# A change to a kernel

A Trainium2 kernel in Tile. Each change is traced through the code before it is run; then its result is given, and at the end why.

## The inputs

From the reference program:

~~~python
kernel_name = 'mk_macaron_d1_jaxref_r4_6a38c8'
~~~

The reference program's inputs, by name, type and shape:

~~~text
L0_attn_resid: float32 [2, 1024, 1024]
L0_attn_Wq: float32 [1024, 1024]
L0_attn_Wk: float32 [1024, 256]
L0_attn_Wv: float32 [1024, 256]
L0_attn_Wo: float32 [1024, 1024]
L0_ffn_gate_w: float32 [8, 1024]
L0_ffn_base_w: float32 [1024, 1024]
L0_ffn_base_b: float32 [1024]
L0_ffn_lora_A: float32 [8, 16, 1024]
L0_ffn_lora_B: float32 [8, 1024, 16]
~~~

## The kernel

This version passes the check below.

~~~python
from collections import deque
from contextlib import ExitStack
import concourse.bass as bass
import concourse.tile as tile
from concourse import bass_isa, mybir
from concourse.masks import make_identity
from concourse._compat import with_exitstack
FP = mybir.dt.float32
FPR = mybir.dt.float32r
HP = mybir.dt.float16
I32 = mybir.dt.int32
AF = mybir.ActivationFunctionType
ALU = mybir.AluOpType
AX = mybir.AxisListType
B, T, D = 2, 1024, 1024
NH, NKV, DH, GRP = 32, 8, 32, 4
E, R = 8, 16
P = 128
KB = D // P
NT = B * T // P
TPB = T // P
EPS = 1e-5
XS = 1024.0
MROW = 32768.0
NEG = 57344.0
LN_PSHIFT = 9.704060527839234
LOOK = 2
SKEW = 2
@with_exitstack
def kernel_body(
    ctx: ExitStack,
    tc: tile.TileContext,
    x_in: bass.AP,
    wb_in: bass.AP,
    a_in: bass.AP,
    g_in: bass.AP,
    lb_in: bass.AP,
    bias_in: bass.AP,
    wq_in: bass.AP,
    wk_in: bass.AP,
    wv_in: bass.AP,
    wo_in: bass.AP,
    cos_in: bass.AP,
    sin_in: bass.AP,
    out: bass.AP,
):
    nc = tc.nc
    xf = x_in.rearrange("b t d -> (b t) d")
    of = out.rearrange("b t d -> (b t) d")
    const = ctx.enter_context(tc.tile_pool(name="const", bufs=1))
    wres = ctx.enter_context(tc.tile_pool(name="wres", bufs=1))
    small = ctx.enter_context(tc.tile_pool(name="small", bufs=3))
    xp = ctx.enter_context(tc.tile_pool(name="xp", bufs=5))
    fpool = ctx.enter_context(tc.tile_pool(name="f32", bufs=2))
    hlp = ctx.enter_context(tc.tile_pool(name="hl", bufs=2))
    tp = ctx.enter_context(tc.tile_pool(name="tp", bufs=4))
    dram = ctx.enter_context(tc.tile_pool(name="dram", bufs=1, space=bass.MemoryType.DRAM))
    p_dense = ctx.enter_context(tc.tile_pool(name="p_dense", bufs=2, space=bass.MemoryType.PSUM))
    p_misc = ctx.enter_context(tc.tile_pool(name="p_misc", bufs=1, space=bass.MemoryType.PSUM))
    ident = const.tile([P, P], FP)
    make_identity(nc, ident)
    negid = const.tile([P, P], HP)
    nc.gpsimd.tensor_scalar(negid, ident, NEG, 0.0, ALU.mult, ALU.add)
    cmask = const.tile([P, GRP, P], HP)
    nc.gpsimd.memset(cmask, 0.0)
    nc.gpsimd.affine_select(
        out=cmask, in_=cmask, compare_op=ALU.is_ge, fill=-NEG, base=0,
        pattern=[[0, GRP], [-1, P]], channel_multiplier=1,
    )
    tri = const.tile([P, E, E], FP)
    nc.gpsimd.memset(tri, 1.0)
    nc.gpsimd.affine_select(
        out=tri, in_=tri, compare_op=ALU.is_gt, fill=0.0, base=0,
        pattern=[[1, E], [-1, E]], channel_multiplier=0,
    )
    mhalf = const.tile([P, 1], FP)
    nc.gpsimd.memset(mhalf, -0.5)
    pshift = const.tile([P, 1], FP)
    nc.gpsimd.memset(pshift, LN_PSHIFT)
    cosT = const.tile([P, TPB, DH], FP)
    sinT = const.tile([P, TPB, DH], FP)
    bb = const.tile([P, D], FP)
    xts, Ts = {}, {}
    def load_x(t):
        xt = xp.tile([P, D], FP, name="xt")
        nc.sync.dma_start(out=xt, in_=xf[bass.ts(t, P), :])
        xts[t] = xt
    load_x(0)
    wb = wres.tile([P, 2, 2, KB, 512], HP)
    ag = wres.tile([P, 2, KB, P + E], HP)
    lbh = wres.tile([P, D], FPR)
    lbl = wres.tile([P, D], FPR)
    wstr = dram.tile([5, 2, P, 2, KB // 2, 512], HP)
    def pow2(ap, name):
        am = small.tile([P, 1], FP, name="am")
        nc.vector.tensor_reduce(am, ap, AX.XY, ALU.max, apply_absolute_value=True)
        ar = small.tile([P, 1], FP, name="ar")
        nc.gpsimd.partition_all_reduce(ar, am, P, bass_isa.ReduceOp.max)
        e = small.tile([P, 1], FP, name="e")
        nc.vector.tensor_scalar(e.bitcast(I32), ar.bitcast(I32), 0x7F800000, None, ALU.bitwise_and)
        nc.vector.tensor_scalar(e, e, 2.0**-60, 2.0**100, ALU.max, ALU.min)
        s = const.tile([P, 1], FP, name="s_" + name)
        nc.vector.reciprocal(s, e)
        nc.vector.tensor_scalar(s, s, 16384.0, None, ALU.mult)
        inv = const.tile([P, 1], FP, name="i_" + name)
        nc.vector.tensor_scalar(inv, e, 1.0 / 16384.0, None, ALU.mult)
        return s, inv
    S, INV = {}, {}
    stage_ctx = ExitStack()
    stg = stage_ctx.enter_context(tc.tile_pool(name="stg", bufs=3))
    spl = stage_ctx.enter_context(tc.tile_pool(name="spl", bufs=2))
    def stage_load(src_list):
        st = stg.tile([P, KB, 512], FP, name="st")
        for dst0, src in src_list:
            n = src.shape[1]
            nc.sync.dma_start(
                out=st[:, :, dst0 : dst0 + n], in_=src.rearrange("(k p) n -> p k n", p=P)
            )
        return st
    def split(hi, lo, src, s, eng):
        if eng == 0:
            nc.scalar.activation(hi, src, AF.Copy, scale=s)
        else:
            nc.gpsimd.tensor_scalar(hi, src, s, None, ALU.mult)
        nc.vector.scalar_tensor_tensor(lo, src, s, hi, ALU.mult, ALU.subtract)
    for n in range(2):
        st = stage_load([(0, wb_in[:, bass.ts(n, 512)])])
        S["b", n], INV["b", n] = pow2(st, f"b{n}")
        for k in range(KB):
            split(wb[:, n, 0, k, :], wb[:, n, 1, k, :], st[:, k, :], S["b", n], k % 2)
        if n == 0:
            st = stage_load([(0, a_in), (P, g_in)])
            sv = st[:, :, 0 : P + E]
            S["a"], INV["a"] = pow2(sv, "a")
            split(ag[:, 0], ag[:, 1], sv, S["a"], 0)
    st = stg.tile([P, D], FP, name="st")
    nc.sync.dma_start(out=st, in_=lb_in)
    for n in range(2):
        c = bass.ts(n, 512)
        nc.scalar.activation(lbh[:, c], st[:, c], AF.Copy, scale=S["b", n])
        nc.vector.scalar_tensor_tensor(
            lbl[:, c], st[:, c], S["b", n], lbh[:, c].bitcast(FP), ALU.mult, ALU.subtract
        )
    nc.sync.dma_start(out=bb, in_=bias_in.partition_broadcast(P))
    nc.gpsimd.tensor_scalar(bb, bb, 0.5, 0.0, ALU.mult, ALU.add)
    uf = []
    for n in range(2):
        u = const.tile([P, 1], FP, name=f"uf{n}")
        nc.vector.tensor_scalar(u, INV["b", n], 0.5 / XS, None, ALU.mult)
        uf.append(u)
    cg = const.tile([P, 1], FP)
    nc.vector.tensor_scalar(cg, INV["a"], 1.0 / XS, None, ALU.mult)
    inva2 = const.tile([P, 1], FP)
    nc.vector.tensor_scalar(inva2, INV["a"], 2.0, None, ALU.mult)
    def prep_stream(ci, srcs, parts):
        st = stage_load(srcs)
        for name, c0, c1 in parts:
            S[name], INV[name] = pow2(st[:, :, c0:c1], "_".join(map(str, name)))
        for h in range(2):
            sp = spl.tile([P, 2, KB // 2, 512], HP, name="sp")
            for k in range(KB // 2):
                for name, c0, c1 in parts:
                    split(
                        sp[:, 0, k, c0:c1], sp[:, 1, k, c0:c1],
                        st[:, h * (KB // 2) + k, c0:c1], S[name], k % 2,
                    )
            nc.sync.dma_start(out=wstr[ci, h], in_=sp)
    def prep_rest():
        nc.sync.dma_start(out=cosT, in_=cos_in.rearrange("(i p) d -> p i d", p=P))
        nc.sync.dma_start(out=sinT, in_=sin_in.rearrange("(i p) d -> p i d", p=P))
        prep_stream(2, [(0, wk_in), (256, wv_in)], [(("k",), 0, 256), (("v",), 256, 512)])
        yield
        prep_stream(0, [(0, wq_in[:, 0:512])], [(("q", 0), 0, 512)])
        yield
        prep_stream(1, [(0, wq_in[:, 512:1024])], [(("q", 1), 0, 512)])
        yield
        prep_stream(3, [(0, wo_in[:, 0:512])], [(("o", 0), 0, 512)])
        yield
        prep_stream(4, [(0, wo_in[:, 512:1024])], [(("o", 1), 0, 512)])
        for n in range(2):
            c = const.tile([P, 1], FP, name=f"cs{n}")
            nc.vector.scalar_tensor_tensor(
                c, INV["q", n], 2.0**26 / (DH**0.5), INV["k",], ALU.mult, ALU.mult
            )
            S["cs", n] = c
            u = const.tile([P, 1], FP, name=f"uo{n}")
            nc.vector.scalar_tensor_tensor(
                u, INV["v",], 1024.0, INV["o", n], ALU.mult, ALU.mult
            )
            S["uo", n] = u
        yield
    def split_transpose(src):
        hl = hlp.tile([P, 2 * D], HP, name="hl")
        nc.gpsimd.tensor_scalar(hl[:, 0:D], src, 1.0, 0.0, ALU.mult, ALU.add)
        nc.vector.tensor_tensor(hl[:, D : 2 * D], src, hl[:, 0:D], ALU.subtract)
        tt = tp.tile([P, 2 * KB, P], HP, name="tt")
        nc.sync.dma_start_transpose(out=tt, in_=hl)
        return tt
    def layernorm(xt):
        st = small.tile([P, 2, 6], FP, name="bst")
        for c in range(2):
            nc.vector.bn_stats(st[:, c, :], xt[:, bass.ts(c, 512)])
        mv = small.tile([P, 2], FP, name="mv")
        nc.vector.bn_aggr(mv, st.rearrange("p a b -> p (a b)"))
        ve = small.tile([P, 1], FP, name="ve")
        nc.gpsimd.tensor_scalar(ve, mv[:, 1:2], EPS, None, ALU.add)
        r = small.tile([P, 1], FP, name="r")
        nc.gpsimd.tensor_tensor(r, ve, mhalf, ALU.pow)
        n1 = small.tile([P, 1], FP, name="n1")
        nc.vector.scalar_tensor_tensor(n1, ve, r, r, ALU.mult, ALU.mult)
        nc.vector.tensor_scalar(n1, n1, -0.5 * XS, 1.5 * XS, ALU.mult, ALU.add)
        rs = small.tile([P, 1], FP, name="rs")
        nc.vector.tensor_tensor(rs, n1, r, ALU.mult)
        nb = small.tile([P, 1], FP, name="nb")
        nc.vector.scalar_tensor_tensor(nb, mv[:, 0:1], -1.0, rs, ALU.mult, ALU.mult)
        xn = fpool.tile([P, D], FP, name="xn")
        nc.scalar.activation(xn, xt, AF.Identity, bias=nb, scale=rs)
        return split_transpose(xn)
    def dense(ps, tt, wsel, n=512, last=True):
        for k in range(KB):
            wh, wl = wsel(k)
            th, tl = tt[:, k, :], tt[:, KB + k, :]
            nc.tensor.matmul(ps, lhsT=th, rhs=wh, start=(k == 0), stop=False)
            nc.tensor.matmul(ps, lhsT=th, rhs=wl, start=False, stop=False)
            nc.tensor.matmul(ps, lhsT=tl, rhs=wh, start=False, stop=(last and k == KB - 1))
            if k % 2 == 1:
                yield
    def dense_streamed(ps, tt, ci):
        halves = []
        for h in range(2):
            w = wsp.tile([P, 2, KB // 2, 512], HP, name="ws")
            nc.sync.dma_start(out=w, in_=wstr[ci, h])
            halves.append(w)
        def wsel(k):
            w = halves[k // (KB // 2)]
            return w[:, 0, k % (KB // 2), :], w[:, 1, k % (KB // 2), :]
        yield from dense(ps, tt, wsel)
    def ffn(xt, tt, done):
        psa = p_misc.tile([P, 512], FP, name="misc")
        yield from dense(psa[:, 0 : P + E], tt, lambda k: (ag[:, 0, k, :], ag[:, 1, k, :]))
        nc.gpsimd.tensor_tensor(xt, xt, bb, ALU.add)
        lg = small.tile([P, E], FP, name="lg")
        nc.scalar.activation(lg, psa[:, P : P + E], AF.Copy, scale=cg)
        nv = small.tile([P, 1], FP, name="nv")
        nc.vector.tensor_reduce(nv, lg, AX.X, ALU.max, negate=True)
        ex = small.tile([P, E], FP, name="ex")
        nc.scalar.activation(ex, lg, AF.Exp, bias=nv)
        fe = lg.unsqueeze(1).to_broadcast([P, E, E])
        ee = lg.unsqueeze(2).to_broadcast([P, E, E])
        gt = small.tile([P, E, E], FP, name="gt", bufs=1)
        eq = small.tile([P, E, E], FP, name="eq", bufs=1)
        nc.vector.tensor_tensor(gt, fe, ee, ALU.is_gt)
        nc.vector.tensor_tensor(eq, fe, ee, ALU.is_equal)
        nc.vector.tensor_tensor(eq, eq, tri, ALU.mult)
        nc.vector.tensor_tensor(gt, gt, eq, ALU.add)
        rk = small.tile([P, E], FP, name="rk")
        nc.vector.tensor_reduce(rk, gt, AX.X, ALU.add)
        nc.vector.scalar_tensor_tensor(ex, rk, 1.5, ex, ALU.is_lt, ALU.mult)
        sm = small.tile([P, 1], FP, name="sm")
        nc.vector.tensor_reduce(sm, ex, AX.X, ALU.add)
        nc.vector.reciprocal(sm, sm)
        nc.vector.tensor_scalar(ex, ex, sm, inva2, ALU.mult, ALU.mult)
        lw = small.tile([P, E, R], FP, name="lw", bufs=2)
        nc.vector.tensor_tensor(
            lw, psa[:, 0:P].rearrange("p (e r) -> p e r", r=R),
            ex.unsqueeze(2).to_broadcast([P, E, R]), ALU.mult,
        )
        psb = [None, None]
        lh = ll = None
        for n in range(2):
            ps = p_dense.tile([P, 512], FP, name="pd")
            psb[n] = ps
            yield from dense(
                ps, tt, lambda k: (wb[:, n, 0, k, :], wb[:, n, 1, k, :]), last=False
            )
            if n == 0:
                pst = p_misc.tile([P, 512], FP, name="misc")
                nc.tensor.transpose(pst[:, 0:P], lw.rearrange("p e r -> p (e r)"), ident)
                lh = small.tile([P, P], FPR, name="lh", bufs=2)
                ll = small.tile([P, P], FPR, name="ll", bufs=2)
                nc.scalar.copy(lh, pst[:, 0:P])
                nc.vector.tensor_tensor(ll, pst[:, 0:P], lh.bitcast(FP), ALU.subtract)
                yield
            c = bass.ts(n, 512)
            nc.tensor.matmul(ps, lhsT=lh, rhs=lbh[:, c], start=False, stop=False)
            nc.tensor.matmul(ps, lhsT=lh, rhs=lbl[:, c], start=False, stop=False)
            nc.tensor.matmul(ps, lhsT=ll, rhs=lbh[:, c], start=False, stop=True)
            nc.vector.scalar_tensor_tensor(xt[:, c], ps, uf[n], xt[:, c], ALU.mult, ALU.add)
            yield
        done()
    def stage_a1(t):
        tt = layernorm(xts[t])
        yield
        def done():
            Ts["x2", t] = layernorm(xts[t])
        yield from ffn(xts[t], tt, done)
        yield
    def rope(ps, n, nh, i):
        qs = rp.tile([P, 16, DH], FP, name="qs")[:, 0:nh, :]
        nc.scalar.activation(qs, ps.rearrange("p (h d) -> p h d", d=DH), AF.Copy, scale=2.0**-23)
        t1 = rp.tile([P, 16, DH], FP, name="t1")[:, 0:nh, :]
        t2 = rp.tile([P, 16, DH], FP, name="t2")[:, 0:nh, :]
        H = DH // 2
        nc.vector.tensor_tensor(
            t1, qs, cosT[:, i, :].unsqueeze(1).to_broadcast([P, nh, DH]), ALU.mult
        )
        nc.gpsimd.tensor_tensor(
            t2[:, :, 0:H], qs[:, :, H:DH],
            sinT[:, i, 0:H].unsqueeze(1).to_broadcast([P, nh, H]), ALU.mult,
        )
        nc.gpsimd.tensor_tensor(
            t2[:, :, H:DH], qs[:, :, 0:H],
            sinT[:, i, H:DH].unsqueeze(1).to_broadcast([P, nh, H]), ALU.mult,
        )
        nc.vector.tensor_tensor(t1, t1, t2, ALU.add)
        return t1
    KT, VA, QS, CTX, CT = {}, {}, {}, {}, {}
    def stage_a2(t):
        i = t % TPB
        tt = Ts.pop(("x2", t))
        ps = p_dense.tile([P, 512], FP, name="pd")
        yield from dense_streamed(ps, tt, 2)
        k1 = rope(ps[:, 0:256], 256, NKV, i)
        v32 = rp.tile([P, NKV, DH], FP, name="v32")
        nc.scalar.activation(
            v32, ps[:, 256:512].rearrange("p (g d) -> p g d", d=DH), AF.Copy, scale=2.0**-20
        )
        va = vp.tile([P, NKV, 2 * DH + 1], HP, name="va")
        nc.gpsimd.memset(va[:, :, DH : DH + 1], 1.0)
        nc.scalar.copy(va[:, :, 0:DH], v32)
        nc.vector.tensor_tensor(va[:, :, DH + 1 :], v32, va[:, :, 0:DH], ALU.subtract)
        VA[t] = va
        ks = kst
        nc.scalar.copy(ks[:, :, 0:DH], k1)
        nc.vector.tensor_tensor(ks[:, :, DH : 2 * DH], k1, ks[:, :, 0:DH], ALU.subtract)
        nc.vector.tensor_copy(ks[:, :, 2 * DH : 3 * DH], ks[:, :, 0:DH])
        kt = ktp.tile([P, NKV, P], HP, name="kt")
        nc.sync.dma_start_transpose(out=kt, in_=ks.rearrange("p g c -> p (g c)"))
        KT[t] = kt
        yield
        qs = qst[t % 2]
        QS[t] = qs
        for n in range(2):
            ps = p_dense.tile([P, 512], FP, name="pd")
            yield from dense_streamed(ps, tt, n)
            q1 = rope(ps, 512, 16, i)
            h = slice(n * 16, n * 16 + 16)
            nc.scalar.copy(qs[:, h, 0:DH], q1)
            nc.vector.tensor_tensor(qs[:, h, 2 * DH : 3 * DH], q1, qs[:, h, 0:DH], ALU.subtract)
            nc.vector.tensor_copy(qs[:, h, DH : 2 * DH], qs[:, h, 0:DH])
            yield
    def qt_load(t, g):
        q = qtp.tile([P, GRP, P], HP, name="qt")
        nc.sync.dma_start_transpose(
            out=q, in_=QS[t][:, g * GRP : (g + 1) * GRP, :].rearrange("p h c -> p (h c)")
        )
        return q
    def unit_s1(t, g):
        b0 = t - t % TPB
        L = t - b0 + 1
        q = qt_load(t, g)
        mx = small.tile([P, TPB, GRP], FP, name="mx")
        for j in range(L):
            ps = p_s1.tile([P, GRP, P], FP, name="s1")
            diag = j == L - 1
            for h in range(GRP):
                nc.tensor.matmul(
                    ps[:, h, :], lhsT=q[0 : 3 * DH, h, :], rhs=KT[b0 + j][0 : 3 * DH, g, :],
                    start=(not diag or h == 0), stop=not diag,
                )
            if diag:
                nc.tensor.matmul(
                    ps.rearrange("p h k -> p (h k)"), lhsT=negid,
                    rhs=cmask.rearrange("p h k -> p (h k)"), start=False, stop=True,
                )
            nc.vector.tensor_reduce(mx[:, j, :], ps, AX.X, ALU.max)
            yield
        if L > 1:
            m = small.tile([P, GRP], FP, name="m4")
            nc.vector.tensor_reduce(m, mx[:, 0:L, :].rearrange("p j h -> p h j"), AX.X, ALU.max)
        else:
            m = mx[:, 0, :]
        hs = slice(g * GRP, (g + 1) * GRP)
        mh = QS[t][:, hs, 3 * DH]
        ml = QS[t][:, hs, 3 * DH + 1]
        nc.vector.tensor_scalar(mh, m, 1.0 / MROW, None, ALU.mult)
        nc.vector.scalar_tensor_tensor(ml, m, 1.0 / MROW, mh, ALU.mult, ALU.subtract)
        Ts["q2", t, g] = qt_load(t, g)
    pend = deque()
    def av_step():
        t, g, j, L, ph, pl, av = pend.popleft()
        b0 = t - t % TPB
        va = VA[b0 + j]
        for h in range(GRP):
            nc.tensor.matmul(
                av[:, h, 0 : DH + 1], lhsT=pl[:, h, :], rhs=va[:, g, 0 : DH + 1],
                start=(j == 0 and h == 0), stop=False, skip_group_check=True,
            )
            nc.tensor.matmul(
                av[:, h, 0 : 2 * DH + 1], lhsT=ph[:, h, :], rhs=va[:, g, :],
                start=False, stop=(j == L - 1), skip_group_check=True,
            )
        if j == L - 1:
            o = pp.tile([P, GRP, 2 * DH + 1], FP, name="o", bufs=2)
            nc.scalar.copy(o, av[:, :, 0 : 2 * DH + 1])
            rc = small.tile([P, GRP], FP, name="rc")
            nc.vector.reciprocal(rc, o[:, :, DH])
            if t not in CTX:
                CTX[t] = fpool.tile([P, D], FP, name="xn")
            o2 = pp.tile([P, GRP, DH], FP, name="o2", bufs=2)
            nc.vector.tensor_tensor(o2, o[:, :, 0:DH], o[:, :, DH + 1 :], ALU.add)
            nc.vector.tensor_tensor(
                CTX[t][:, g * P : (g + 1) * P].rearrange("p (h d) -> p h d", d=DH),
                o2, rc.unsqueeze(2).to_broadcast([P, GRP, DH]), ALU.mult,
            )
            if g == NKV - 1:
                CT[t] = split_transpose(CTX.pop(t))
    def unit_s2(t, g):
        b0 = t - t % TPB
        L = t - b0 + 1
        q = Ts.pop(("q2", t, g))
        K = 3 * DH + 2
        cs = S["cs", g // 4]
        av = p_av.tile([P, GRP, P], FP, name="av")
        for j in range(L):
            ps = p_s2.tile([P, GRP, P], FP, name="s2")
            nc.tensor.matmul(
                ps.rearrange("p h k -> p (h k)"), lhsT=KT[b0 + j][0:K, g, :],
                rhs=q[0:K].rearrange("p h k -> p (h k)"), start=True, stop=True,
            )
            p32 = pp.tile([P, GRP, P], FP, name="p32", bufs=3)
            nc.scalar.activation(p32, ps, AF.Exp, bias=pshift, scale=cs)
            if j == L - 1:
                nc.gpsimd.affine_select(
                    out=p32, in_=p32, compare_op=ALU.is_ge, fill=0.0, base=0,
                    pattern=[[0, GRP], [1, P]], channel_multiplier=-1,
                )
            ph = pp.tile([P, GRP, P], HP, name="ph", bufs=3)
            pl = pp.tile([P, GRP, P], HP, name="pl", bufs=3)
            nc.gpsimd.tensor_scalar(ph, p32, 1.0, 0.0, ALU.mult, ALU.add)
            nc.vector.tensor_tensor(pl, p32, ph, ALU.subtract)
            pend.append((t, g, j, L, ph, pl, av))
            while len(pend) > SKEW:
                av_step()
            yield
    def stage_c1(t):
        tt = CT.pop(t)
        xt = xts[t]
        for n in range(2):
            ps = p_dense.tile([P, 512], FP, name="pd")
            yield from dense_streamed(ps, tt, 3 + n)
            c = bass.ts(n, 512)
            nc.vector.scalar_tensor_tensor(xt[:, c], ps, S["uo", n], xt[:, c], ALU.mult, ALU.add)
            yield
        Ts["x3", t] = layernorm(xt)
        yield
    def stage_c2(t):
        xt = xts[t]
        yield from ffn(xt, Ts.pop(("x3", t)), lambda: None)
        nc.sync.dma_start(out=of[bass.ts(t, P), :], in_=xt)
        xts.pop(t)
        yield
    def roundrobin(gens):
        gens = list(gens)
        while gens:
            for g in list(gens):
                try:
                    next(g)
                    yield
                except StopIteration:
                    gens.remove(g)
    load_x(1)
    for _ in roundrobin([stage_a1(0), prep_rest()]):
        pass
    stage_ctx.close()
    wsp = ctx.enter_context(tc.tile_pool(name="ws", bufs=3))
    rp = ctx.enter_context(tc.tile_pool(name="rp", bufs=1))
    ktp = ctx.enter_context(tc.tile_pool(name="kt", bufs=TPB + 1))
    vp = ctx.enter_context(tc.tile_pool(name="va", bufs=TPB + 1))
    qtp = ctx.enter_context(tc.tile_pool(name="qt", bufs=5))
    pp = ctx.enter_context(tc.tile_pool(name="pp", bufs=2))
    stat = ctx.enter_context(tc.tile_pool(name="stat", bufs=1))
    p_s1 = ctx.enter_context(tc.tile_pool(name="p_s1", bufs=2, space=bass.MemoryType.PSUM))
    p_s2 = ctx.enter_context(tc.tile_pool(name="p_s2", bufs=2, space=bass.MemoryType.PSUM))
    p_av = ctx.enter_context(tc.tile_pool(name="p_av", bufs=1, space=bass.MemoryType.PSUM))
    qst = [stat.tile([P, NH, P], HP, name=f"qst{j}") for j in range(2)]
    kst = stat.tile([P, NKV, P], HP)
    for j in range(2):
        nc.gpsimd.memset(qst[j][:, :, 3 * DH :], 0.0)
    nc.gpsimd.memset(kst[:, :, 3 * DH : 3 * DH + 2], -MROW)
    nc.gpsimd.memset(kst[:, :, 3 * DH + 2 :], 0.0)
    units = [(t, g) for t in range(NT) for g in range(NKV)]
    def step(t):
        if t + 3 < NT and t + 3 not in xts:
            load_x(t + 3)
        gens = []
        if 0 <= t + 1 < NT:
            gens.append(stage_a2(t + 1))
        if 0 <= t - 1 < NT:
            gens.append(stage_c1(t - 1))
        if 0 <= t + 2 < NT and t + 2 >= 1:
            gens.append(stage_a1(t + 2))
        if 0 <= t - 2 < NT:
            gens.append(stage_c2(t - 2))
        npieces = 14 * len(gens)
        dn = roundrobin(gens)
        if not 0 <= t < NT:
            for _ in dn:
                pass
            return
        L = t % TPB + 1
        nslots = L * NKV
        done = 0.0
        slot = 0
        for g in range(NKV):
            u = t * NKV + g + LOOK
            s1 = unit_s1(*units[u]) if u < len(units) else iter(())
            if u < len(units) and units[u][0] != t:
                for _ in dn:
                    pass
            for _ in unit_s2(t, g):
                next(s1, None)
                slot += 1
                while done < npieces * slot / nslots:
                    next(dn, None)
                    done += 1
            for _ in s1:
                pass
        while pend:
            av_step()
        for _ in dn:
            pass
    load_x(2)
    step(-1)
    for u in range(LOOK):
        for _ in unit_s1(*units[u]):
            pass
    for t in range(NT + 2):
        step(t)
_OUTS = [((2, 1024, 1024), "float32")]
def _rope_tables():
    import math
    import numpy as np
    f = np.float32
    idx = np.arange(0, DH, 2, dtype=f) / f(DH)
    freq = f(1.0 / (2.0 * math.pi)) * np.power(f(500000.0), -idx, dtype=f)
    factor, lo, hi, l0 = 32.0, 1.0, 4.0, 2048
    scaled = np.where(freq < f(lo / l0), freq / f(factor), freq)
    smooth = np.clip((f(l0) * freq - f(lo)) / f(hi - lo), f(0.0), f(1.0))
    mid = (f(1.0) - smooth) * (freq / f(factor)) + smooth * freq
    freq = np.where((freq >= f(lo / l0)) & (freq <= f(hi / l0)), mid, scaled)
    phase = (f(2.0 * math.pi) * np.arange(T, dtype=f))[:, None] * freq[None, :]
    cos, sin = np.cos(phase), np.sin(phase)
    return (
        np.ascontiguousarray(np.concatenate([cos, cos], axis=-1).astype(f)),
        np.ascontiguousarray(np.concatenate([-sin, sin], axis=-1).astype(f)),
    )
def kernel(**inputs):
    import numpy as _np
    import concourse.bacc as _bacc
    import concourse.tile as _tile
    from concourse import mybir as _mybir
    from concourse.bass_utils import run_bass_kernel_spmd as _run
    cos, sin = _rope_tables()
    lay = {
        "x": inputs["L0_attn_resid"],
        "wb": inputs["L0_ffn_base_w"].T,
        "la": inputs["L0_ffn_lora_A"].reshape(E * R, D).T,
        "gw": inputs["L0_ffn_gate_w"].T,
        "lb": inputs["L0_ffn_lora_B"].transpose(0, 2, 1).reshape(E * R, D),
        "bias": inputs["L0_ffn_base_b"],
        "wq": inputs["L0_attn_Wq"],
        "wk": inputs["L0_attn_Wk"],
        "wv": inputs["L0_attn_Wv"],
        "wo": inputs["L0_attn_Wo"],
        "cos": cos,
        "sin": sin,
    }
    nc = _bacc.Bacc("TRN2", target_bir_lowering=False, num_devices=1)
    arrays, args = {}, []
    for name, a in lay.items():
        a = _np.ascontiguousarray(a)
        arrays[f"in_{name}_dram"] = a
        args.append(nc.dram_tensor(f"in_{name}_dram", a.shape, _mybir.dt.from_np(a.dtype), kind="ExternalInput").ap())
    for i, (shape, dtype) in enumerate(_OUTS):
        dt = _mybir.dt.from_np(_np.dtype(dtype))
        args.append(nc.dram_tensor(f"out_{i}_dram", shape, dt, kind="ExternalOutput").ap())
    with _tile.TileContext(nc) as tc:
        kernel_body(tc, *args)
    r = _run(nc, [arrays], core_ids=[0])
    got = tuple(r.results[0][f"out_{i}_dram"] for i in range(len(_OUTS)))
    return got[0]
~~~

## The check

Each version is built for the chip and then run in the instruction-level simulator with its race detector on. The run must end, and the outputs must be finite and agree with the reference within bounds. A version can fail by a data race, a semaphore race, a deadlock, NaN or inf, wrong values, a read of memory that it has not written, or a refusal by the build. The simulator fills memory that was never written with NaN and refuses most reads of bytes that still belong to an earlier tile. Tile gives a tile its slot at its first write; tiles of one tag take their slots in the order in which the code first writes them, while other ready work may be reordered; a deadlock over slots is found when the kernel is built.

## Change 1, to the kernel above

~~~diff
--- before.py
+++ after.py
@@ -25,7 +25,8 @@
 NEG = 57344.0
 LN_PSHIFT = 9.704060527839234
 LOOK = 2
-SKEW = 2
+SKEW = 3
+POOL_PL = (1, 3)
 @with_exitstack
 def kernel_body(
     ctx: ExitStack,
@@ -57,15 +58,23 @@
     dram = ctx.enter_context(tc.tile_pool(name="dram", bufs=1, space=bass.MemoryType.DRAM))
     p_dense = ctx.enter_context(tc.tile_pool(name="p_dense", bufs=2, space=bass.MemoryType.PSUM))
     p_misc = ctx.enter_context(tc.tile_pool(name="p_misc", bufs=1, space=bass.MemoryType.PSUM))
+    wsp = ctx.enter_context(tc.tile_pool(name="ws", bufs=3))
+    rp = ctx.enter_context(tc.tile_pool(name="rp", bufs=1))
+    ktp = ctx.enter_context(tc.tile_pool(name="kt", bufs=TPB + 1))
+    vp = ctx.enter_context(tc.tile_pool(name="va", bufs=TPB + 1))
+    stat = ctx.enter_context(tc.tile_pool(name="stat", bufs=1))
+    p_s1 = ctx.enter_context(tc.tile_pool(name="p_s1", bufs=2, space=bass.MemoryType.PSUM))
+    p_s2 = ctx.enter_context(tc.tile_pool(name="p_s2", bufs=2, space=bass.MemoryType.PSUM))
+    p_av = ctx.enter_context(tc.tile_pool(name="p_av", bufs=1, space=bass.MemoryType.PSUM))
     ident = const.tile([P, P], FP)
     make_identity(nc, ident)
     negid = const.tile([P, P], HP)
     nc.gpsimd.tensor_scalar(negid, ident, NEG, 0.0, ALU.mult, ALU.add)
-    cmask = const.tile([P, GRP, P], HP)
+    cmask = const.tile([P, P], HP)
     nc.gpsimd.memset(cmask, 0.0)
     nc.gpsimd.affine_select(
         out=cmask, in_=cmask, compare_op=ALU.is_ge, fill=-NEG, base=0,
-        pattern=[[0, GRP], [-1, P]], channel_multiplier=1,
+        pattern=[[-1, P]], channel_multiplier=1,
     )
     tri = const.tile([P, E, E], FP)
     nc.gpsimd.memset(tri, 1.0)
@@ -80,6 +89,12 @@
     cosT = const.tile([P, TPB, DH], FP)
     sinT = const.tile([P, TPB, DH], FP)
     bb = const.tile([P, D], FP)
+    qst = [stat.tile([P, NH, P], HP, name=f"qst{j}") for j in range(2)]
+    kst = stat.tile([P, NKV, P], HP)
+    for j in range(2):
+        nc.gpsimd.memset(qst[j][:, :, 3 * DH :], 0.0)
+    nc.gpsimd.memset(kst[:, :, 3 * DH : 3 * DH + 2], -MROW)
+    nc.gpsimd.memset(kst[:, :, 3 * DH + 2 :], 0.0)
     xts, Ts = {}, {}
     def load_x(t):
         xt = xp.tile([P, D], FP, name="xt")
@@ -91,92 +106,109 @@
     lbh = wres.tile([P, D], FPR)
     lbl = wres.tile([P, D], FPR)
     wstr = dram.tile([5, 2, P, 2, KB // 2, 512], HP)
-    def pow2(ap, name):
-        am = small.tile([P, 1], FP, name="am")
-        nc.vector.tensor_reduce(am, ap, AX.XY, ALU.max, apply_absolute_value=True)
+    HK = KB // 2
+    S, INV = {}, {}
+    stage_ctx = ExitStack()
+    stg = stage_ctx.enter_context(tc.tile_pool(name="stg", bufs=3))
+    def piece(pool, srcs, h):
+        st = pool.tile([P, HK, 512], FP, name="st" if pool is stg else "ws")
+        c = 0
+        for src in srcs:
+            n = src.shape[1]
+            nc.sync.dma_start(
+                out=st[:, :, c : c + n],
+                in_=src[h * (D // 2) : (h + 1) * (D // 2), :].rearrange("(k p) n -> p k n", p=P),
+            )
+            c += n
+        return st
+    def pow2(aps, name):
+        am = small.tile([P, 2], FP, name="am")
+        for j, ap in enumerate(aps):
+            nc.vector.tensor_reduce(am[:, j : j + 1], ap, AX.XY, ALU.max, apply_absolute_value=True)
+        nc.vector.tensor_tensor(am[:, 0:1], am[:, 0:1], am[:, 1:2], ALU.max)
         ar = small.tile([P, 1], FP, name="ar")
-        nc.gpsimd.partition_all_reduce(ar, am, P, bass_isa.ReduceOp.max)
+        nc.gpsimd.partition_all_reduce(ar, am[:, 0:1], P, bass_isa.ReduceOp.max)
         e = small.tile([P, 1], FP, name="e")
         nc.vector.tensor_scalar(e.bitcast(I32), ar.bitcast(I32), 0x7F800000, None, ALU.bitwise_and)
         nc.vector.tensor_scalar(e, e, 2.0**-60, 2.0**100, ALU.max, ALU.min)
-        s = const.tile([P, 1], FP, name="s_" + name)
+        tag = "_".join(map(str, name))
+        s = const.tile([P, 1], FP, name="s_" + tag)
         nc.vector.reciprocal(s, e)
         nc.vector.tensor_scalar(s, s, 16384.0, None, ALU.mult)
-        inv = const.tile([P, 1], FP, name="i_" + name)
+        inv = const.tile([P, 1], FP, name="i_" + tag)
         nc.vector.tensor_scalar(inv, e, 1.0 / 16384.0, None, ALU.mult)
-        return s, inv
-    S, INV = {}, {}
-    stage_ctx = ExitStack()
-    stg = stage_ctx.enter_context(tc.tile_pool(name="stg", bufs=3))
-    spl = stage_ctx.enter_context(tc.tile_pool(name="spl", bufs=2))
-    def stage_load(src_list):
-        st = stg.tile([P, KB, 512], FP, name="st")
-        for dst0, src in src_list:
-            n = src.shape[1]
-            nc.sync.dma_start(
-                out=st[:, :, dst0 : dst0 + n], in_=src.rearrange("(k p) n -> p k n", p=P)
-            )
-        return st
-    def split(hi, lo, src, s, eng):
-        if eng == 0:
-            nc.scalar.activation(hi, src, AF.Copy, scale=s)
-        else:
-            nc.gpsimd.tensor_scalar(hi, src, s, None, ALU.mult)
+        S[name], INV[name] = s, inv
+    def split(hi, lo, src, s):
+        nc.scalar.activation(hi, src, AF.Copy, scale=s)
         nc.vector.scalar_tensor_tensor(lo, src, s, hi, ALU.mult, ALU.subtract)
-    for n in range(2):
-        st = stage_load([(0, wb_in[:, bass.ts(n, 512)])])
-        S["b", n], INV["b", n] = pow2(st, f"b{n}")
+    def prep_base(n):
+        src = [wb_in[:, bass.ts(n, 512)]]
+        sts = [piece(wsp if n == 0 else stg, src, h) for h in range(2)]
+        yield
+        pow2(sts, ("b", n))
+        yield
         for k in range(KB):
-            split(wb[:, n, 0, k, :], wb[:, n, 1, k, :], st[:, k, :], S["b", n], k % 2)
-        if n == 0:
-            st = stage_load([(0, a_in), (P, g_in)])
-            sv = st[:, :, 0 : P + E]
-            S["a"], INV["a"] = pow2(sv, "a")
-            split(ag[:, 0], ag[:, 1], sv, S["a"], 0)
-    st = stg.tile([P, D], FP, name="st")
-    nc.sync.dma_start(out=st, in_=lb_in)
-    for n in range(2):
-        c = bass.ts(n, 512)
-        nc.scalar.activation(lbh[:, c], st[:, c], AF.Copy, scale=S["b", n])
-        nc.vector.scalar_tensor_tensor(
-            lbl[:, c], st[:, c], S["b", n], lbh[:, c].bitcast(FP), ALU.mult, ALU.subtract
-        )
-    nc.sync.dma_start(out=bb, in_=bias_in.partition_broadcast(P))
-    nc.gpsimd.tensor_scalar(bb, bb, 0.5, 0.0, ALU.mult, ALU.add)
-    uf = []
-    for n in range(2):
-        u = const.tile([P, 1], FP, name=f"uf{n}")
-        nc.vector.tensor_scalar(u, INV["b", n], 0.5 / XS, None, ALU.mult)
-        uf.append(u)
-    cg = const.tile([P, 1], FP)
-    nc.vector.tensor_scalar(cg, INV["a"], 1.0 / XS, None, ALU.mult)
-    inva2 = const.tile([P, 1], FP)
-    nc.vector.tensor_scalar(inva2, INV["a"], 2.0, None, ALU.mult)
+            split(wb[:, n, 0, k, :], wb[:, n, 1, k, :], sts[k // HK][:, k % HK, :], S["b", n])
+            yield
+    def prep_gate():
+        sts = []
+        for h in range(2):
+            st = (wsp if h == 0 else stg).tile([P, HK, P + E], FP, name="ws" if h == 0 else "st")
+            for c, src in ((0, a_in), (P, g_in)):
+                nc.sync.dma_start(
+                    out=st[:, :, c : c + src.shape[1]],
+                    in_=src[h * (D // 2) : (h + 1) * (D // 2), :].rearrange("(k p) n -> p k n", p=P),
+                )
+            sts.append(st)
+        yield
+        pow2(sts, ("a",))
+        cg = const.tile([P, 1], FP)
+        nc.vector.tensor_scalar(cg, INV["a",], 1.0 / XS, None, ALU.mult)
+        inva2 = const.tile([P, 1], FP)
+        nc.vector.tensor_scalar(inva2, INV["a",], 2.0, None, ALU.mult)
+        S["cg"], S["inva2"] = cg, inva2
+        yield
+        for h in range(2):
+            k = slice(h * HK, (h + 1) * HK)
+            split(ag[:, 0, k], ag[:, 1, k], sts[h], S["a",])
+            yield
+    def prep_lora():
+        st = stg.tile([P, D], FP, name="st")
+        nc.sync.dma_start(out=st, in_=lb_in)
+        nc.sync.dma_start(out=bb, in_=bias_in.partition_broadcast(P))
+        yield
+        for n in range(2):
+            c = bass.ts(n, 512)
+            nc.scalar.activation(lbh[:, c], st[:, c], AF.Copy, scale=S["b", n])
+            nc.vector.scalar_tensor_tensor(
+                lbl[:, c], st[:, c], S["b", n], lbh[:, c].bitcast(FP), ALU.mult, ALU.subtract
+            )
+            u = const.tile([P, 1], FP, name=f"uf{n}")
+            nc.vector.tensor_scalar(u, INV["b", n], 0.5 / XS, None, ALU.mult)
+            S["uf", n] = u
+        nc.gpsimd.tensor_scalar(bb, bb, 0.5, 0.0, ALU.mult, ALU.add)
+        yield
     def prep_stream(ci, srcs, parts):
-        st = stage_load(srcs)
+        sts = [piece(stg, srcs, h) for h in range(2)]
+        yield
         for name, c0, c1 in parts:
-            S[name], INV[name] = pow2(st[:, :, c0:c1], "_".join(map(str, name)))
+            pow2([st[:, :, c0:c1] for st in sts], name)
+            yield
         for h in range(2):
-            sp = spl.tile([P, 2, KB // 2, 512], HP, name="sp")
-            for k in range(KB // 2):
+            sp = wsp.tile([P, 2, HK, 512], HP, name="ws")
+            for k in range(HK):
                 for name, c0, c1 in parts:
-                    split(
-                        sp[:, 0, k, c0:c1], sp[:, 1, k, c0:c1],
-                        st[:, h * (KB // 2) + k, c0:c1], S[name], k % 2,
-                    )
+                    split(sp[:, 0, k, c0:c1], sp[:, 1, k, c0:c1], sts[h][:, k, c0:c1], S[name])
+                yield
             nc.sync.dma_start(out=wstr[ci, h], in_=sp)
     def prep_rest():
         nc.sync.dma_start(out=cosT, in_=cos_in.rearrange("(i p) d -> p i d", p=P))
         nc.sync.dma_start(out=sinT, in_=sin_in.rearrange("(i p) d -> p i d", p=P))
-        prep_stream(2, [(0, wk_in), (256, wv_in)], [(("k",), 0, 256), (("v",), 256, 512)])
-        yield
-        prep_stream(0, [(0, wq_in[:, 0:512])], [(("q", 0), 0, 512)])
-        yield
-        prep_stream(1, [(0, wq_in[:, 512:1024])], [(("q", 1), 0, 512)])
-        yield
-        prep_stream(3, [(0, wo_in[:, 0:512])], [(("o", 0), 0, 512)])
-        yield
-        prep_stream(4, [(0, wo_in[:, 512:1024])], [(("o", 1), 0, 512)])
+        yield from prep_stream(2, [wk_in, wv_in], [(("k",), 0, 256), (("v",), 256, 512)])
+        for n in range(2):
+            yield from prep_stream(n, [wq_in[:, bass.ts(n, 512)]], [(("q", n), 0, 512)])
+        for n in range(2):
+            yield from prep_stream(3 + n, [wo_in[:, bass.ts(n, 512)]], [(("o", n), 0, 512)])
         for n in range(2):
             c = const.tile([P, 1], FP, name=f"cs{n}")
             nc.vector.scalar_tensor_tensor(
@@ -225,22 +257,31 @@
             nc.tensor.matmul(ps, lhsT=tl, rhs=wh, start=False, stop=(last and k == KB - 1))
             if k % 2 == 1:
                 yield
+    stream = deque()
+    def prefetch(ci):
+        for h in range(2):
+            w = wsp.tile([P, 2, KB // 2, 512], HP, name="ws")
+            nc.sync.dma_start(out=w, in_=wstr[ci, h])
+            stream.append((ci, w))
+    order = deque()
     def dense_streamed(ps, tt, ci):
         halves = []
         for h in range(2):
-            w = wsp.tile([P, 2, KB // 2, 512], HP, name="ws")
-            nc.sync.dma_start(out=w, in_=wstr[ci, h])
+            c, w = stream.popleft()
+            assert c == ci
             halves.append(w)
         def wsel(k):
             w = halves[k // (KB // 2)]
             return w[:, 0, k % (KB // 2), :], w[:, 1, k % (KB // 2), :]
         yield from dense(ps, tt, wsel)
+        if order:
+            prefetch(order.popleft())
     def ffn(xt, tt, done):
         psa = p_misc.tile([P, 512], FP, name="misc")
         yield from dense(psa[:, 0 : P + E], tt, lambda k: (ag[:, 0, k, :], ag[:, 1, k, :]))
         nc.gpsimd.tensor_tensor(xt, xt, bb, ALU.add)
         lg = small.tile([P, E], FP, name="lg")
-        nc.scalar.activation(lg, psa[:, P : P + E], AF.Copy, scale=cg)
+        nc.scalar.activation(lg, psa[:, P : P + E], AF.Copy, scale=S["cg"])
         nv = small.tile([P, 1], FP, name="nv")
         nc.vector.tensor_reduce(nv, lg, AX.X, ALU.max, negate=True)
         ex = small.tile([P, E], FP, name="ex")
@@ -259,12 +300,13 @@
         sm = small.tile([P, 1], FP, name="sm")
         nc.vector.tensor_reduce(sm, ex, AX.X, ALU.add)
         nc.vector.reciprocal(sm, sm)
-        nc.vector.tensor_scalar(ex, ex, sm, inva2, ALU.mult, ALU.mult)
-        lw = small.tile([P, E, R], FP, name="lw", bufs=2)
+        nc.vector.tensor_scalar(ex, ex, sm, S["inva2"], ALU.mult, ALU.mult)
+        lw = small.tile([P, E, R], FP, name="lw", bufs=1)
         nc.vector.tensor_tensor(
             lw, psa[:, 0:P].rearrange("p (e r) -> p e r", r=R),
             ex.unsqueeze(2).to_broadcast([P, E, R]), ALU.mult,
         )
+        yield True
         psb = [None, None]
         lh = ll = None
         for n in range(2):
@@ -276,8 +318,8 @@
             if n == 0:
                 pst = p_misc.tile([P, 512], FP, name="misc")
                 nc.tensor.transpose(pst[:, 0:P], lw.rearrange("p e r -> p (e r)"), ident)
-                lh = small.tile([P, P], FPR, name="lh", bufs=2)
-                ll = small.tile([P, P], FPR, name="ll", bufs=2)
+                lh = small.tile([P, P], FPR, name="lh", bufs=1)
+                ll = small.tile([P, P], FPR, name="ll", bufs=1)
                 nc.scalar.copy(lh, pst[:, 0:P])
                 nc.vector.tensor_tensor(ll, pst[:, 0:P], lh.bitcast(FP), ALU.subtract)
                 yield
@@ -285,8 +327,9 @@
             nc.tensor.matmul(ps, lhsT=lh, rhs=lbh[:, c], start=False, stop=False)
             nc.tensor.matmul(ps, lhsT=lh, rhs=lbl[:, c], start=False, stop=False)
             nc.tensor.matmul(ps, lhsT=ll, rhs=lbh[:, c], start=False, stop=True)
-            nc.vector.scalar_tensor_tensor(xt[:, c], ps, uf[n], xt[:, c], ALU.mult, ALU.add)
-            yield
+            nc.vector.scalar_tensor_tensor(xt[:, c], ps, S["uf", n], xt[:, c], ALU.mult, ALU.add)
+            if n == 0:
+                yield True
         done()
     def stage_a1(t):
         tt = layernorm(xts[t])
@@ -294,7 +337,7 @@
         def done():
             Ts["x2", t] = layernorm(xts[t])
         yield from ffn(xts[t], tt, done)
-        yield
+        yield True
     def rope(ps, n, nh, i):
         qs = rp.tile([P, 16, DH], FP, name="qs")[:, 0:nh, :]
         nc.scalar.activation(qs, ps.rearrange("p (h d) -> p h d", d=DH), AF.Copy, scale=2.0**-23)
@@ -321,7 +364,7 @@
         ps = p_dense.tile([P, 512], FP, name="pd")
         yield from dense_streamed(ps, tt, 2)
         k1 = rope(ps[:, 0:256], 256, NKV, i)
-        v32 = rp.tile([P, NKV, DH], FP, name="v32")
+        v32 = rp.tile([P, 16, DH], FP, name="qs")[:, 0:NKV, :]
         nc.scalar.activation(
             v32, ps[:, 256:512].rearrange("p (g d) -> p g d", d=DH), AF.Copy, scale=2.0**-20
         )
@@ -337,7 +380,7 @@
         kt = ktp.tile([P, NKV, P], HP, name="kt")
         nc.sync.dma_start_transpose(out=kt, in_=ks.rearrange("p g c -> p (g c)"))
         KT[t] = kt
-        yield
+        yield True
         qs = qst[t % 2]
         QS[t] = qs
         for n in range(2):
@@ -348,7 +391,7 @@
             nc.scalar.copy(qs[:, h, 0:DH], q1)
             nc.vector.tensor_tensor(qs[:, h, 2 * DH : 3 * DH], q1, qs[:, h, 0:DH], ALU.subtract)
             nc.vector.tensor_copy(qs[:, h, DH : 2 * DH], qs[:, h, 0:DH])
-            yield
+            yield True
     def qt_load(t, g):
         q = qtp.tile([P, GRP, P], HP, name="qt")
         nc.sync.dma_start_transpose(
@@ -358,20 +401,20 @@
     def unit_s1(t, g):
         b0 = t - t % TPB
         L = t - b0 + 1
-        q = qt_load(t, g)
+        q = Ts.pop(("q1", (t, g)))
         mx = small.tile([P, TPB, GRP], FP, name="mx")
         for j in range(L):
             ps = p_s1.tile([P, GRP, P], FP, name="s1")
             diag = j == L - 1
             for h in range(GRP):
                 nc.tensor.matmul(
-                    ps[:, h, :], lhsT=q[0 : 3 * DH, h, :], rhs=KT[b0 + j][0 : 3 * DH, g, :],
+                    ps[:, h, :], lhsT=q[:, h, :], rhs=KT[b0 + j][:, g, :],
                     start=(not diag or h == 0), stop=not diag,
                 )
             if diag:
                 nc.tensor.matmul(
-                    ps.rearrange("p h k -> p (h k)"), lhsT=negid,
-                    rhs=cmask.rearrange("p h k -> p (h k)"), start=False, stop=True,
+                    ps, lhsT=negid, rhs=cmask.unsqueeze(1).to_broadcast([P, GRP, P]),
+                    start=False, stop=True,
                 )
             nc.vector.tensor_reduce(mx[:, j, :], ps, AX.X, ALU.max)
             yield
@@ -387,6 +430,7 @@
         nc.vector.scalar_tensor_tensor(ml, m, 1.0 / MROW, mh, ALU.mult, ALU.subtract)
         Ts["q2", t, g] = qt_load(t, g)
     pend = deque()
+    slots = [0]
     def av_step():
         t, g, j, L, ph, pl, av = pend.popleft()
         b0 = t - t % TPB
@@ -407,7 +451,7 @@
             nc.vector.reciprocal(rc, o[:, :, DH])
             if t not in CTX:
                 CTX[t] = fpool.tile([P, D], FP, name="xn")
-            o2 = pp.tile([P, GRP, DH], FP, name="o2", bufs=2)
+            o2 = pp.tile([P, GRP, DH], FP, name="o2", bufs=1)
             nc.vector.tensor_tensor(o2, o[:, :, 0:DH], o[:, :, DH + 1 :], ALU.add)
             nc.vector.tensor_tensor(
                 CTX[t][:, g * P : (g + 1) * P].rearrange("p (h d) -> p h d", d=DH),
@@ -419,14 +463,13 @@
         b0 = t - t % TPB
         L = t - b0 + 1
         q = Ts.pop(("q2", t, g))
-        K = 3 * DH + 2
         cs = S["cs", g // 4]
         av = p_av.tile([P, GRP, P], FP, name="av")
         for j in range(L):
             ps = p_s2.tile([P, GRP, P], FP, name="s2")
             nc.tensor.matmul(
-                ps.rearrange("p h k -> p (h k)"), lhsT=KT[b0 + j][0:K, g, :],
-                rhs=q[0:K].rearrange("p h k -> p (h k)"), start=True, stop=True,
+                ps.rearrange("p h k -> p (h k)"), lhsT=KT[b0 + j][:, g, :],
+                rhs=q.rearrange("p h k -> p (h k)"), start=True, stop=True,
             )
             p32 = pp.tile([P, GRP, P], FP, name="p32", bufs=3)
             nc.scalar.activation(p32, ps, AF.Exp, bias=pshift, scale=cs)
@@ -435,10 +478,12 @@
                     out=p32, in_=p32, compare_op=ALU.is_ge, fill=0.0, base=0,
                     pattern=[[0, GRP], [1, P]], channel_multiplier=-1,
                 )
-            ph = pp.tile([P, GRP, P], HP, name="ph", bufs=3)
-            pl = pp.tile([P, GRP, P], HP, name="pl", bufs=3)
-            nc.gpsimd.tensor_scalar(ph, p32, 1.0, 0.0, ALU.mult, ALU.add)
-            nc.vector.tensor_tensor(pl, p32, ph, ALU.subtract)
+            ph = pp.tile([P, GRP, P], HP, name="ph", bufs=4)
+            pl = pp.tile([P, GRP, P], HP, name="pl", bufs=4)
+            nc.scalar.copy(ph, p32)
+            eng = nc.gpsimd if slots[0] % 5 in POOL_PL else nc.vector
+            slots[0] += 1
+            eng.tensor_tensor(pl, p32, ph, ALU.subtract)
             pend.append((t, g, j, L, ph, pl, av))
             while len(pend) > SKEW:
                 av_step()
@@ -451,15 +496,16 @@
             yield from dense_streamed(ps, tt, 3 + n)
             c = bass.ts(n, 512)
             nc.vector.scalar_tensor_tensor(xt[:, c], ps, S["uo", n], xt[:, c], ALU.mult, ALU.add)
-            yield
+            if n == 0:
+                yield True
         Ts["x3", t] = layernorm(xt)
-        yield
+        yield True
     def stage_c2(t):
         xt = xts[t]
         yield from ffn(xt, Ts.pop(("x3", t)), lambda: None)
         nc.sync.dma_start(out=of[bass.ts(t, P), :], in_=xt)
         xts.pop(t)
-        yield
+        yield True
     def roundrobin(gens):
         gens = list(gens)
         while gens:
@@ -469,55 +515,94 @@
                     yield
                 except StopIteration:
                     gens.remove(g)
+    def run(g):
+        for _ in g:
+            pass
+    def beside(*gens):
+        gens = list(gens)
+        while gens:
+            for g in list(gens):
+                try:
+                    next(g)
+                except StopIteration:
+                    gens.remove(g)
+    pb0, pg, pb1, pl = prep_base(0), prep_gate(), prep_base(1), prep_lora()
+    for g in (pb0, pg, pb1):
+        next(g)
+    a1 = [stage_a1(t) for t in range(3)]
     load_x(1)
-    for _ in roundrobin([stage_a1(0), prep_rest()]):
-        pass
+    next(pl)
+    load_x(2)
+    next(a1[0])
+    run(pb0)
+    run(pg)
+    run(pb1)
+    run(pl)
+    def seq_a1():
+        for t in range(3):
+            if t + 1 < 3:
+                next(a1[t + 1])
+            yield from a1[t]
+    beside(seq_a1(), prep_rest())
     stage_ctx.close()
-    wsp = ctx.enter_context(tc.tile_pool(name="ws", bufs=3))
-    rp = ctx.enter_context(tc.tile_pool(name="rp", bufs=1))
-    ktp = ctx.enter_context(tc.tile_pool(name="kt", bufs=TPB + 1))
-    vp = ctx.enter_context(tc.tile_pool(name="va", bufs=TPB + 1))
-    qtp = ctx.enter_context(tc.tile_pool(name="qt", bufs=5))
     pp = ctx.enter_context(tc.tile_pool(name="pp", bufs=2))
-    stat = ctx.enter_context(tc.tile_pool(name="stat", bufs=1))
-    p_s1 = ctx.enter_context(tc.tile_pool(name="p_s1", bufs=2, space=bass.MemoryType.PSUM))
-    p_s2 = ctx.enter_context(tc.tile_pool(name="p_s2", bufs=2, space=bass.MemoryType.PSUM))
-    p_av = ctx.enter_context(tc.tile_pool(name="p_av", bufs=1, space=bass.MemoryType.PSUM))
-    qst = [stat.tile([P, NH, P], HP, name=f"qst{j}") for j in range(2)]
-    kst = stat.tile([P, NKV, P], HP)
-    for j in range(2):
-        nc.gpsimd.memset(qst[j][:, :, 3 * DH :], 0.0)
-    nc.gpsimd.memset(kst[:, :, 3 * DH : 3 * DH + 2], -MROW)
-    nc.gpsimd.memset(kst[:, :, 3 * DH + 2 :], 0.0)
+    qtp = ctx.enter_context(tc.tile_pool(name="qt", bufs=6))
     units = [(t, g) for t in range(NT) for g in range(NKV)]
+    def chunks(gens, seq):
+        for key in seq:
+            g = gens.get(key)
+            if g is None:
+                continue
+            for end in g:
+                yield
+                if end:
+                    break
+        for g in gens.values():
+            for _ in g:
+                yield
+    SEQ = ["a2", "c2", "a1", "a2", "c1", "c2", "a2", "a1", "c1", "c2", "a1"]
+    def step_gens(t):
+        gens = {}
+        if 0 <= t + 1 < NT:
+            gens["a2"] = stage_a2(t + 1)
+        if 0 <= t - 1 < NT:
+            gens["c1"] = stage_c1(t - 1)
+        if 0 <= t + 2 < NT and t + 2 >= 3:
+            gens["a1"] = stage_a1(t + 2)
+        if 0 <= t - 2 < NT:
+            gens["c2"] = stage_c2(t - 2)
+        return gens
+    def streamed_order(t):
+        left = {"a2": [2, 0, 1] if 0 <= t + 1 < NT else [], "c1": [3, 4] if 0 <= t - 1 < NT else []}
+        return [left[k].pop(0) for k in SEQ if left.get(k)]
+    for t in range(-1, NT + 2):
+        order.extend(streamed_order(t))
+    def qt1(u):
+        if u < len(units):
+            Ts["q1", units[u]] = qt_load(*units[u])
     def step(t):
         if t + 3 < NT and t + 3 not in xts:
             load_x(t + 3)
-        gens = []
-        if 0 <= t + 1 < NT:
-            gens.append(stage_a2(t + 1))
-        if 0 <= t - 1 < NT:
-            gens.append(stage_c1(t - 1))
-        if 0 <= t + 2 < NT and t + 2 >= 1:
-            gens.append(stage_a1(t + 2))
-        if 0 <= t - 2 < NT:
-            gens.append(stage_c2(t - 2))
-        npieces = 14 * len(gens)
-        dn = roundrobin(gens)
+        gens = step_gens(t)
+        npieces = sum({"a1": 4 * 3 + 4, "a2": 15, "c1": 11, "c2": 4 * 3 + 4}[k] for k in gens)
+        if "a1" in gens:
+            next(gens["a1"])
+        dn = chunks(gens, SEQ)
         if not 0 <= t < NT:
             for _ in dn:
                 pass
             return
         L = t % TPB + 1
         nslots = L * NKV
-        done = 0.0
+        done = 0
         slot = 0
         for g in range(NKV):
             u = t * NKV + g + LOOK
             s1 = unit_s1(*units[u]) if u < len(units) else iter(())
-            if u < len(units) and units[u][0] != t:
+            if u + 1 < len(units) and units[u + 1][0] != t and u + 1 == (t + 1) * NKV:
                 for _ in dn:
                     pass
+            qt1(u + 1)
             for _ in unit_s2(t, g):
                 next(s1, None)
                 slot += 1
@@ -526,16 +611,19 @@
                     done += 1
             for _ in s1:
                 pass
-        while pend:
-            av_step()
         for _ in dn:
             pass
-    load_x(2)
+    prefetch(order.popleft())
     step(-1)
+    qt1(0)
     for u in range(LOOK):
+        qt1(u + 1)
         for _ in unit_s1(*units[u]):
             pass
     for t in range(NT + 2):
+        if t == NT:
+            while pend:
+                av_step()
         step(t)
 _OUTS = [((2, 1024, 1024), "float32")]
 def _rope_tables():
~~~

### Trace

1. The diff, in order.
- `SKEW` goes 2 to 3, and `POOL_PL` is new.
- Pools `ws`, `rp`, `kt`, `va`, `stat`, `p_s1`, `p_s2`, `p_av` open at the top. `cmask` becomes [P, P]. The `qst`/`kst` memsets move up.
- Weight preparation becomes generators over `stg` and `ws`, and `spl` goes. `pow2` takes two halves.
- `prefetch`, `stream` and `order` replace the weight loads inside `dense_streamed`.
- `ffn` gains `yield True` marks, and `lw`, `lh`, `ll` go from `bufs=2` to `bufs=1`.
- `v32` takes tag `qs`.
- `unit_s1` contracts over all 128 rows and takes a preloaded `q1`. `unit_s2` also uses 128 rows.
- `ph`/`pl` get 4 slots and `o2` one. The split moves to ScalarE, with part of the subtraction on GpSimd.
- `roundrobin` gives way to `chunks` with `SEQ`. The `pend` drain moves to `t == NT`.

2. SBUF bytes per partition, with 32-byte padding.
- const: 7424 + 28·32 = 8320. wres: 32768 + 4352 + 8192 = 45312.
- xp 20480, f32 8192, hl 8192, tp 16384, small about 4160.
- ws 24576, rp 6144, kt 18432, va 9·1056 = 9504, stat 18432.
- Sum 188128. With `stg` at 3·8192 = 24576 the total is 212704, against about 212,800. It fits by about 100 bytes.
- After `stage_ctx.close()`: pp is 6144 + 4096 + 4096 + 2·1056 + 512 = 16960, and qt is 6144. That makes 23104, below the 24576 released.
- PSUM: 2 + 1 + 2 + 2 + 1 = 8 banks. It fits.

3. Preparation slots. `ws` gets two tiles from `prep_base(0)` and one from `prep_gate`. `stg` gets one from the gate and two from `prep_base(1)`. The LoRA tile is the fourth `st` and waits for the gate's second half. That half is freed by `split(ag[:, 0, k], ...)`, which needs only its own load and `pow2`. `lbh` reads `S["b", 1]` after `run(pb1)`. This closes.

4. Streamed weights. For a full step, `streamed_order` gives 2, 0, 3, 1, 4 from `SEQ`. `stage_a2` yields True after stream 2, then 0, then 1, and `stage_c1` after 3 and 4. `assert c == ci` holds. A prefetch is emitted after the dense matmuls that use the previous tiles, so three slots suffice. This closes at `prefetch(order.popleft())` following `yield from dense`.

5. The deferred `pend` drain. Does `CT.pop(t)` in `stage_c1` come before `CT[t-1]` exists? Three entries carry over, and the third `av_step` runs in slot 3 before its yield. The tightest step with `c1` is t = 8: nslots = 8, npieces = 58, so by the end of slot 2 some 15 pieces have run. Ahead of `c1` in `SEQ` stand about 20 pieces (a2, c2, a1, a2). The key exists in time. `ph`/`pl` reach 4 live tiles and have 4 slots.

6. Operands. `eng.tensor_tensor(pl, p32, ph, ...)` on GpSimd reads and writes SBUF only, so it does not touch PSUM, which GpSimd cannot access. `v32` in tag `qs` follows the last read of `k1`'s `qs`, by t1/t2. It closes.

7. `lw` with `bufs=1`. Are two `ffn` generators ever open at once? `SEQ = ["a2", "c2", "a1", "a2", "c1", "c2", ...]`, and a chunk ends at a true yield. In `ffn` the first `yield True` stands right after the write of `lw`, before the transpose that reads it. Steps −1 and 0 have neither c2 nor a1; step 1 has a1(3) only. Step 2 has c2(0) and a1(4).

8. Step 2 by hand, over tags `misc` (one PSUM slot) and `lw` (one slot).
- c2 chunk 1: `psa(c2)` takes the misc slot and `lw(c2)` takes the lw slot. After `lw(c2)` is written, `psa(c2)` has no more readers and is released.
- a1 chunk 1: `psa(a1)` takes the misc slot. `lg` is read from it. Then `nc.vector.tensor_tensor(lw, psa[:, 0:P]..., ...)` needs the lw slot, still held by `lw(c2)`.
- c2 chunk 2: the base matmuls go to `p_dense`. Then `pst = p_misc.tile(..., name="misc")` and `nc.tensor.transpose(pst[:, 0:P], lw...)`. This is the only reader of `lw(c2)`, and its output needs the misc slot, still held by `psa(a1)`.

9. Can reordering free either slot? `psa(a1)` is released only after `lw(a1)` is written. `lw(a1)` gets its slot only after `transpose(c2)` has read `lw(c2)`. `transpose(c2)` gets a misc slot only after `psa(a1)` is released. Could `pst(c2)` go ahead of `psa(a1)`? Tiles of one tag are first written in code order, and `psa(a1)` comes first. Could `lw(a1)` use another slot? `small.tile([P, E, R], FP, name="lw", bufs=1)` leaves none. The cycle closes on every schedule. With the old `bufs=2`, `lw(a1)` had its own slot, `psa(a1)` was released, and the transpose could run.

10. `lh`/`ll` at one slot each: c2 writes them in its n = 0 pass and needs them again for n = 1. a1's n = 0 pass ends at the second `a1` of `SEQ`, before the last c2 chunk. There `lh(a1)` waits for c2's final LoRA matmuls, while `pst(a1)` holds misc. c2 needs no further misc tile and uses `p_dense`. a1's open `pd` holds one of two slots, and the other remains for `c1` and c2 in turn. No second certain cycle is shown.

11. Stale shift rows. `unit_s1` now contracts rows 96 and 97, where `kst` holds `-MROW`. `stage_a2` rewrites only columns 0:96 of `qst[t % 2]`, so at t = 2 the preloaded `q1` carries `mh`/`ml` from t = 0. The measured maximum is then m − m_old, and the exponent in `unit_s2` peaks at `LN_PSHIFT` + cs·m_old. exp(9.704) is 16384, so cs·m_old above about 1.39 exceeds fp16's 65504 in `ph`. That would give inf, depending on the data. A smaller shift cancels in the softmax. This is a real risk, but it arises only in a run.

12. Weighing. The stale rows (step 11) are data-dependent and need a kernel that builds. The ring between `lw` and `misc` (steps 8 and 9) is certain from step 2 on, and it is found while slots are allotted at build. Space is tight but fits by the sum in step 2. The forecast is a slot deadlock.

Verdict before the run: it deadlocks (chance of passing: 3 in 100).

### Result

The version deadlocked.

~~~text
DeadlockException: Deadlock detected!
Tile va_12163 (needed by I-12164, InstMemset from kernel.py::372) is waiting for a slot of tag 'va' (without tag= or offset=, a tile's tag is its name) of pool 'va' (bufs=9); all of that tag's slots are held by va_1012, va_10301, va_1240, va_1673, va_2563, va_3777, va_5133, va_6687, va_8395.
Tile xt_2444 (needed by I-2445, InstDMACopy from kernel.py::101) is waiting for a slot of tag 'xt' (without tag= or offset=, a tile's tag is its name) of pool 'xp' (bufs=5); all of that tag's slots are held by xt_1131, xt_137, xt_1545, xt_161, xt_166.
Tile lw_2786 (needed by I-2787, InstTensorTensor from kernel.py::305) is waiting for a slot of tag 'lw' (without tag= or offset=, a tile's tag is its name) of pool 'small' (bufs=1); all of that tag's slots are held by lw_2685.
Tile misc_3085 (needed by I-3086, InstMatmult from kernel.py::320) is waiting for a slot of tag 'misc' (without tag= or offset=, a tile's tag is its name) of pool 'p_misc' (bufs=1); all of that tag's slots are held by misc_2709.
Tile ws_3256 (needed by I-3257, InstDMACopy from kernel.py::264) is waiting for a slot of tag 'ws' (without tag= or offset=, a tile's tag is its name) of pool 'ws' (bufs=3); all of that tag's slots are held by ws_3173, ws_3175, ws_3254.
Tile pd_3229 (needed by I-3230, InstMatmult from kernel.py::255) is waiting for a slot of tag 'pd' (without tag= or offset=, a tile's tag is its name) of pool 'p_dense' (bufs=2); all of that tag's slots are held by pd_2997, pd_3188.
Tile o2_4111 (needed by I-4112, InstTensorTensor from kernel.py::455) is waiting for a slot of tag 'o2' (without tag= or offset=, a tile's tag is its name) of pool 'pp' (bufs=1); all of that tag's slots are held by o2_3939.
Tile av_4329 (needed by I-4448, InstMatmult from kernel.py::439) is waiting for a slot of tag 'av' (without tag= or offset=, a tile's tag is its name) of pool 'p_av' (bufs=1); all of that tag's slots are held by av_4180.
[cut]
~~~

## Trying a fix

Steps 8 and 9 found this fault: `lw_2786` waits for the one slot that `lw_2685` holds, and `misc_3085`, the transpose at line 320, waits for `misc_2709`. The set-off is `SEQ`, which puts an `a1` chunk between the first two `c2` chunks. Separately, step 11's stale rows need the 96-row contraction back.

~~~diff
--- before.py
+++ after.py
@@ -409,5 +409,5 @@
             for h in range(GRP):
                 nc.tensor.matmul(
-                    ps[:, h, :], lhsT=q[:, h, :], rhs=KT[b0 + j][:, g, :],
+                    ps[:, h, :], lhsT=q[0 : 3 * DH, h, :], rhs=KT[b0 + j][0 : 3 * DH, g, :],
                     start=(not diag or h == 0), stop=not diag,
                 )
@@ -561,5 +561,5 @@
             for _ in g:
                 yield
-    SEQ = ["a2", "c2", "a1", "a2", "c1", "c2", "a2", "a1", "c1", "c2", "a1"]
+    SEQ = ["a2", "c2", "c2", "a2", "c1", "c2", "a2", "a1", "a1", "c1", "a1"]
     def step_gens(t):
         gens = {}
~~~

All three `c2` chunks now precede the first ffn chunk of `a1`, so single slots of `lw`, `lh`, `ll` and `misc` suffice, and no space is added. Streams stay 2, 0, 3, 1, 4. Ahead of `c1` stand 21 pieces; at t = 8 slot 2 ends with 15, and `CT` is set in slot 3. The 96-row slices exclude old shifts. The risk is another fault that the deadlock hid. Chance of passing: 83 in 100.

The patched version passed the check.

The run confirms that the ring is gone and that the values agree in the simulator; the patched version was not run on a chip. The new `SEQ` cures the ring by order and keeps the single slots. It gives up the interleaving, in the code, of the `a1` and `c2` ffn bodies. The 96-row slices also take back the 128-row contraction in `unit_s1`. No run tested that hunk alone, so step 11's risk of inf remains unproven.

## Why change 1 failed

The deciding rule comes from the check text: tiles of one tag are first written in code order, so reordering cannot put c2's `pst` ahead of a1's `psa`. `p_misc` has one slot in the passing kernel too. What protected that kernel was `lw` with `bufs=2`: the second `lw` had a slot, so `psa` was released.

The build stops while the instructions are being ordered, so no program exists and nothing reaches a chip.

The trace in hindsight. The forecast was right, and steps 7 to 9 decided it. Recounted: 28 small constants and const 8320, the sum 188128, 212704 against about 212,800, 23104 against 24576, and 58 pieces with 15 issued by the end of slot 2 and 20 ahead of c1 (21 in the patched version).

The stop at build confirms the ring. It leaves step 11 open: no run had the stale rows 96 and 97 in the contraction of `unit_s1`. The patched version does not have that fault, since it reads `q[0 : 3 * DH, h, :]` and `KT[b0 + j][0 : 3 * DH, g, :]` again.

To carry over. When a change cuts a tag's slots or moves generator yields, find the generators that can be open together. Check that their waits for slots close no ring: one waits for a slot that another holds, and that holder cannot release it until the first has released a slot of its own. A wait in one direction only, such as that for `lh` in step 10, is no deadlock.
